# Hartley spectral mixing, an AFNO layer, and top-4 mixture of experts

A Trainium2 kernel in Tile, and a series of changes to it. Each change is traced through the code, then its result is given.

The kernel runs in four stages whose own pools open and close one after another, with `modes` and `wraw` kept over the first two and `const` and the DRAM tile `o1d` throughout. The first two stages turn each batch of `x` into 20 by 20 modes with the `fwd1` and `fwd2` matmuls, blur them over the batch into `xs`, mix channels mode by mode and leave the result in `ot`. The third stage computes group-norm statistics from `ot`, scales it, and sends a 32 by 32 spectrum through `w1` and Gelu to `o1d`. The last stage rebuilds a map per batch from `bm` and `inv1`, computes pixels, features and a top-4 gate, and accumulates two shared and four selected experts into `h` before storing it. Matmul results land in PSUM and are read out by ScalarE and VectorE, and the semaphore waits are derived from which tiles each instruction reads and writes.

## The inputs

The reference program's inputs, by name, type and shape:

~~~text
x: float32 [16, 64, 128, 128]
L0_conv_w1: float32 [64, 64, 20, 20]
L1_conv_gn1_w: float32 [64]
L1_conv_gn1_b: float32 [64]
L1_conv_afno_w1: float32 [2, 4, 16, 16]
L1_conv_afno_b1: float32 [2, 4, 16]
L1_conv_afno_w2: float32 [2, 4, 16, 16]
L1_conv_afno_b2: float32 [2, 4, 16]
L1_conv_gn2_w: float32 [64]
L1_conv_gn2_b: float32 [64]
L1_conv_fe_w: float32 [64, 64]
L1_conv_fe_b: float32 [64]
L1_conv_g1_w: float32 [128, 64]
L1_conv_g1_b: float32 [128]
L1_conv_bn1_g: float32 [128]
L1_conv_bn1_b: float32 [128]
L1_conv_bn1_rm: float32 [128]
L1_conv_bn1_rv: float32 [128]
L1_conv_ca_w1: float32 [8, 128]
L1_conv_ca_b1: float32 [8]
L1_conv_ca_w2: float32 [128, 8]
L1_conv_ca_b2: float32 [128]
L1_conv_g2_w: float32 [64, 128]
L1_conv_g2_b: float32 [64]
L1_conv_bn2_g: float32 [64]
L1_conv_bn2_b: float32 [64]
L1_conv_bn2_rm: float32 [64]
L1_conv_bn2_rv: float32 [64]
L1_conv_g3_w: float32 [16, 64]
L1_conv_g3_b: float32 [16]
L1_conv_shared_w: float32 [2, 64, 64]
L1_conv_shared_b: float32 [2, 64]
L1_conv_expert_w: float32 [16, 64, 64]
L1_conv_expert_b: float32 [16, 64]
~~~

## The kernel

This version passes the check below.

~~~python
import math
from contextlib import ExitStack
import numpy as np
import concourse.bass as bass
import concourse.tile as tile
from concourse import mybir
from concourse._compat import with_exitstack
F32 = mybir.dt.float32
AF = mybir.ActivationFunctionType
ALU = mybir.AluOpType
AX = mybir.AxisListType
PSUM = bass.MemoryType.PSUM
DRAM = bass.MemoryType.DRAM
NB, C, N = 16, 64, 128
K = 20
NM = K * K
CH = 100
MD = 32
NE, TOPK = 16, 4
EPS = 1e-5
KR, KC = 116, 105
NCH = 8
CT = 1024
(V_B1, V_FEB, V_GN2W, V_GN2B, V_G1B, V_BN1G, V_BN1B, V_BN1M, V_BN1V, V_CAB1, V_CAB2,
 V_G2B, V_BN2G, V_BN2B, V_BN2M, V_BN2V, V_SHB, V_EXB) = list(range(17)) + [18]
V_N = V_EXB + NE
def blur_matrix(n):
    x = np.arange(-4, 5, dtype=np.float32)
    k = np.exp(np.float32(-0.5) * x ** 2)
    k = (k / k.sum()).astype(np.float64)
    m = np.zeros((n, n))
    for i in range(n):
        for t in range(9):
            m[i, min(max(i + t - 4, 0), n - 1)] += k[t]
    return m
def constant_tables():
    th = 2 * np.pi / N
    n, k20, m32 = np.arange(N), np.arange(K), np.arange(MD)
    mask = (np.abs(np.fft.fftfreq(N)) <= 0.25).astype(np.float64)
    blur = blur_matrix(N)
    ang = th * np.outer(n, k20)
    fwd1 = np.stack([np.cos(ang), np.sin(ang)], -1).reshape(N, 2 * K)
    fwd2 = np.zeros((N, K, 2, K))
    for k1 in range(K):
        ph = ang + th * (k1 + k20)[None, :]
        fwd2[:, k1, 0] = 0.5 * (np.cos(ang) - np.sin(ph))
        fwd2[:, k1, 1] = 0.5 * (-np.sin(ang) - np.cos(ph))
    e = np.exp(1j * th * np.outer(n, np.arange(K + 1)))
    e1, e2 = blur @ e, mask[:, None] * (blur @ e)
    a32 = th * np.outer(m32, n)
    inv1, inv2 = np.zeros((KR, N)), np.zeros((KC, N))
    inv1[:32], inv1[32:64] = np.cos(a32), -np.sin(a32)
    inv1[64:85], inv1[96:116] = e1.real.T, -e1.imag.T[1:]
    cj = np.where(m32 == 0, 1.0, 2.0)[:, None] / N
    inv2[:32], inv2[32:64] = cj * np.cos(a32), -cj * np.sin(a32)
    inv2[64:85], inv2[85:105] = e2.real.T, -e2.imag.T[1:]
    inv1 = inv1.reshape(KR, 2, N // 2).transpose(0, 2, 1).reshape(KR, N)
    fm = np.exp(-1j * th * np.outer(m32, n))
    p1, q1, p2, q2 = fm @ e1, fm @ e1.conj(), fm @ e2, fm @ e2.conj()
    spec = np.zeros((K, K, MD, MD), complex)
    f1 = np.concatenate([e1.real, e1.imag[:, 1:]], 1)
    f2 = np.concatenate([e2.real, e2.imag[:, 1:], np.ones((N, 1))], 1)
    r1, r2 = np.linalg.qr(f1, mode="r"), np.linalg.qr(f2, mode="r")
    m1, m2 = e1.mean(0), e2.mean(0)
    mean, dev = np.zeros((K, K)), np.zeros((41 * 42, K, K))
    for k2 in range(K):
        for k1 in range(K):
            spec[k2, k1] = 0.5 * (
                np.outer(p1[:, k1], p2[:, k2]) + np.outer(q1[:, k1], q2[:, k2])
                + 1j * np.outer(p1[:, k1 + 1], p2[:, k2 + 1])
                - 1j * np.outer(q1[:, k1 + 1], q2[:, k2 + 1])
            )
            mean[k2, k1] = (m1[k1] * m2[k2] + 1j * m1[k1 + 1] * m2[k2 + 1]).real
            z = np.zeros((41, 42))
            z[k1, k2] += 1
            if k1 and k2:
                z[20 + k1, 20 + k2] -= 1
            z[k1 + 1, 21 + k2] -= 1
            z[21 + k1, k2 + 1] -= 1
            z[0, 41] -= mean[k2, k1]
            dev[:, k2, k1] = (r1 @ z @ r2.T).ravel()
    spec = spec.reshape(NM, MD * MD) / N
    spec = np.stack([spec.real, spec.imag], 1)
    dev = np.linalg.qr(dev.reshape(41 * 42, NM), mode="r") / N
    def chunked(a):
        a = a.reshape(4, CH, -1)
        return a.transpose(1, 0, 2)
    sel = np.zeros((CH, 12, 52))
    for v, (part, loc) in enumerate(SEL):
        for k1 in range(K):
            if part != "prev":
                sel[loc * K + k1, 2 * v, k1] = 1
                if k1:
                    sel[loc * K + k1, 2 * v + 1, 32 + k1 - 1] = -1
            if part != "this":
                lp = loc if part == "prev" else loc - 1
                sel[lp * K + k1, 2 * v, 32 + k1] = 1
                sel[lp * K + k1, 2 * v + 1, k1 + 1] = 1
    half = np.arange(128) % 64
    grp = (half[:, None] // 8 == half[None, :] // 8) / 16.0
    e_, f_ = np.meshgrid(np.arange(NE), np.arange(NE), indexing="ij")
    lower = np.broadcast_to((f_ < e_).reshape(1, NE * NE), (128, NE * NE))
    ranks = np.broadcast_to(np.repeat(np.arange(TOPK), NE)[None], (128, TOPK * NE))
    out = {
        "fwd1": fwd1,
        "fwd2": fwd2.reshape(N, 2 * NM),
        "inv1": inv1,
        "inv2": inv2,
        "spec": chunked(spec.reshape(NM, 2 * MD * MD)),
        "dev": chunked(dev.T.copy()),
        "mean": chunked(np.repeat(mean.reshape(NM, 1), 128, 1)),
        "blurc": blur_matrix(C).T * 2.0 ** -14,
        "sel": sel.reshape(CH, 12 * 52),
        "grp": grp,
        "lower": lower,
        "ranks": ranks,
    }
    return {k: np.ascontiguousarray(v, dtype=np.float32) for k, v in out.items()}
SEL = [("both", 1), ("both", 2), ("both", 3), ("both", 4), ("this", 0), ("prev", 4)]
def sel_terms(col):
    j2, t = (col, 0) if col < 21 else (col - 20, 1)
    if j2 % 5:
        return [(j2 // 5, 2 * (j2 % 5 - 1) + t)]
    terms = []
    if j2 < K:
        terms.append((j2 // 5, 8 + t))
    if j2:
        terms.append((j2 // 5 - 1, 10 + t))
    return terms
@with_exitstack
def hartley_afno_moe_kernel(ctx: ExitStack, tc: tile.TileContext, a: dict, out: bass.AP):
    nc = tc.nc
    P = 128
    const = ctx.enter_context(tc.tile_pool(name="const", bufs=1))
    dram = ctx.enter_context(tc.tile_pool(name="dram", bufs=1, space=DRAM))
    def load(pool, name, shape, eng=None):
        t = pool.tile(shape, F32, name=name + "_sb", tag=name)
        src = a[name]
        if len(shape) == 3 and len(src.shape) == 2:
            src = src.rearrange("p (a b) -> p a b", b=shape[2])
        (eng or nc.sync).dma_start(t, src)
        return t
    ot = const.tile([CH, 4, NB * C], F32, name="ot")
    st = const.tile([P, NB * C], F32, name="st")
    o1d = dram.tile([NB, P, MD * MD], F32, name="o1d")
    with tc.tile_pool(name="modes", bufs=1) as mp, tc.tile_pool(name="wraw", bufs=5) as wrp:
        xs = mp.tile([P, NB, NM], F32, name="xs")
        gb = blur_matrix(NB)
        with tc.tile_pool(name="f_x", bufs=6) as xp, tc.tile_pool(name="f_t", bufs=2) as tp, \
                tc.tile_pool(name="f_c", bufs=1) as fc, \
                tc.tile_pool(name="f_p1", bufs=4, space=PSUM) as pp1, \
                tc.tile_pool(name="f_p2", bufs=2, space=PSUM) as pp2:
            fwd1 = load(fc, "fwd1", [P, 2 * K], nc.gpsimd)
            fwd2 = load(fc, "fwd2", [P, 2 * K, K], nc.gpsimd)
            seen = set()
            for b in range(NB):
                t1 = tp.tile([P, 2 * K, 2, C], F32, name="t1")
                for c0 in range(0, C, 16):
                    xt = xp.tile([P, 16, N], F32, name="xt")
                    nc.sync.dma_start(xt, a["x"][b, :, c0:c0 + 16])
                    for g in range(2):
                        ps = pp1.tile([P, 8, 2 * K], F32, name="ps1")
                        for i in range(8):
                            nc.tensor.matmul(ps[:, i, :], lhsT=xt[:, g * 8 + i, :], rhs=fwd1,
                                             start=True, stop=True)
                        cs = slice(c0 + g * 8, c0 + g * 8 + 8)
                        src = ps.rearrange("p c j -> p j c")
                        nc.vector.tensor_copy(t1[:, :, 0, cs], src)
                        nc.scalar.copy(t1[:, :, 1, cs], src)
                ps = pp2.tile([P, K, K], F32, name="ps2")
                for k1 in range(K):
                    for t in range(2):
                        j = 2 * k1 + t
                        nc.tensor.matmul(ps[:, k1, :], lhsT=t1[:, j].rearrange("p d c -> p (d c)"),
                                         rhs=fwd2[:, j, :], start=(t == 0), stop=(t == 1))
                xm = tp.tile([P, K, K], F32, name="xm")
                nc.scalar.copy(xm[0:C], ps[0:C])
                up = slice(C, P)
                nc.scalar.copy(xm[up, 0:1, 0:1], ps[up, 0:1, 0:1])
                nc.scalar.copy(xm[up, 0:1, 1:K], ps[up, 0:1, K - 1:0:-1])
                nc.scalar.copy(xm[up, 1:K, 0:1], ps[up, K - 1:0:-1, 0:1])
                nc.scalar.copy(xm[up, 1:K, 1:K], ps[up, K - 1:0:-1, K - 1:0:-1])
                xf = xm.rearrange("p a b -> p (a b)")
                for bo in range(NB):
                    g = float(gb[bo, b])
                    if g == 0.0:
                        continue
                    if bo in seen:
                        nc.vector.scalar_tensor_tensor(xs[:, bo, :], xf, g, xs[:, bo, :],
                                                       ALU.mult, ALU.add)
                    else:
                        nc.vector.tensor_scalar(xs[:, bo, :], xf, g, None, ALU.mult)
                        seen.add(bo)
        with tc.tile_pool(name="m_o", bufs=1) as op, tc.tile_pool(name="m_w", bufs=2) as wp, \
                tc.tile_pool(name="m_p", bufs=3, space=PSUM) as pp, \
                tc.tile_pool(name="m_p2", bufs=2, space=PSUM) as pp2:
            sgn = op.tile([P, 1], F32, name="sgn")
            nc.vector.memset(sgn[0:C], 1.0)
            nc.vector.memset(sgn[C:P], -1.0)
            blurc = load(op, "blurc", [C, C], nc.gpsimd)
            om = op.tile([C, NB, NM], F32, name="om")
            omk = om.rearrange("o b (k2 k1) -> o k1 k2 b", k1=K)
            def raw(k1):
                t = wrp.tile([P, K, C], F32, name="wraw")
                for h in range(2):
                    nc.sync.dma_start(t[h * C:(h + 1) * C], a["w"][k1])
                return t
            def mix(k1, mine, other):
                w = wp.tile([P, K, C], F32, name="wmix")
                nc.vector.scalar_tensor_tensor(w[:, 0], other[:, 0], sgn, mine[:, 0],
                                               ALU.mult, ALU.add)
                nc.vector.scalar_tensor_tensor(w[:, 1:K], other[:, K - 1:0:-1], sgn, mine[:, 1:K],
                                               ALU.mult, ALU.add)
                ps = pp.tile([C, K, NB], F32, name="psm")
                for k2 in range(K):
                    nc.tensor.matmul(ps[:, k2, :], lhsT=w[:, k2, :], rhs=xs[:, :, k1 * K + k2],
                                     start=True, stop=True)
                nc.scalar.copy(omk[:, k1], ps)
            for k1 in range(K // 2 + 1):
                kn = (-k1) % K
                mine = raw(k1)
                if kn == k1:
                    mix(k1, mine, mine)
                else:
                    other = raw(kn)
                    mix(k1, mine, other)
                    mix(kn, other, mine)
            for ch in range(4):
                for b0 in range(0, NB, 8):
                    ps = pp2.tile([CH, 8, C], F32, name="pst")
                    for i in range(8):
                        nc.tensor.matmul(ps[:, i, :], lhsT=om[:, b0 + i, ch * CH:(ch + 1) * CH],
                                         rhs=blurc, start=True, stop=True)
                    dst = ot[:, ch, b0 * C:(b0 + 8) * C]
                    src = ps.rearrange("p b c -> p (b c)")
                    if b0:
                        nc.scalar.copy(dst, src)
                    else:
                        nc.vector.tensor_copy(dst, src)
    with tc.tile_pool(name="s_c", bufs=1) as sc, tc.tile_pool(name="s_w", bufs=2) as sw, \
            tc.tile_pool(name="s_p1", bufs=3, space=PSUM) as pp1, \
            tc.tile_pool(name="s_p2", bufs=2, space=PSUM) as pp2, \
            tc.tile_pool(name="s_p3", bufs=2, space=PSUM) as pp3:
        dev = load(sc, "dev", [CH, 4, NM])
        mean = load(sc, "mean", [CH, 4, P])
        gn1 = load(sc, "gn1", [P, 2, C])
        w1 = load(sc, "w1", [P, P])
        vec = load(const, "vec", [P, V_N])
        spec = load(sc, "spec", [CH, 4, 2 * MD * MD])
        nc.scalar.mul(w1[C:P, 0:C], w1[C:P, 0:C], -1.0)
        ones = sc.tile([P, P], F32, name="ones")
        nc.vector.memset(ones, 1.0)
        mhalf = const.tile([P, NB * 8], F32, name="mhalf")
        nc.vector.memset(mhalf, -0.5)
        dc = sc.tile([1, 1], F32, name="dc")
        nc.vector.memset(dc, float(N))
        mu = sc.tile([P, NB * C], F32, name="mu")
        va = sc.tile([P, NB * C], F32, name="va")
        for h in range(2):
            cols = slice(h * 512, (h + 1) * 512)
            sq = sw.tile([CH, 4, 512], F32, name="sq")
            for rc in range(4):
                ps = pp1.tile([P, 512], F32, name="psd")
                for kc in range(4):
                    nc.tensor.matmul(ps[:CH], lhsT=dev[:, kc, rc * CH:(rc + 1) * CH],
                                     rhs=ot[:, kc, cols], start=(kc == 0), stop=(kc == 3))
                nc.scalar.activation(sq[:, rc], ps[:CH], AF.Square)
            psm = pp1.tile([P, 512], F32, name="psd")
            psv = pp1.tile([P, 512], F32, name="psd")
            for kc in range(4):
                nc.tensor.matmul(psm, lhsT=mean[:, kc, :], rhs=ot[:, kc, cols],
                                 start=(kc == 0), stop=(kc == 3))
            nc.vector.tensor_copy(mu[:, cols], psm)
            for rc in range(4):
                nc.tensor.matmul(psv, lhsT=ones[:CH], rhs=sq[:, rc], start=(rc == 0), stop=(rc == 3))
            nc.vector.tensor_copy(va[:, cols], psv)
        G = NB * 8
        grouped = lambda t: t.rearrange("p (g i) -> p g i", i=8)
        over = lambda t: t.unsqueeze(2).to_broadcast([P, G, 8])
        gm = sc.tile([P, G], F32, name="gm")
        nc.vector.tensor_reduce(gm, grouped(mu), AX.X, ALU.add)
        nc.vector.tensor_scalar(gm, gm, 0.125, None, ALU.mult)
        d = sc.tile([P, NB * C], F32, name="d")
        nc.vector.tensor_tensor(grouped(d), grouped(mu), over(gm), ALU.subtract)
        nc.vector.tensor_tensor(d, d, d, ALU.mult)
        nc.vector.tensor_tensor(d, d, va, ALU.add)
        gv = sc.tile([P, G], F32, name="gv")
        nc.vector.tensor_reduce(gv, grouped(d), AX.X, ALU.add)
        nc.vector.tensor_scalar(gv, gv, 0.125, EPS, ALU.mult, ALU.add)
        nc.gpsimd.tensor_tensor(gv, gv, mhalf, ALU.pow)
        by_c = lambda t: t.rearrange("p (b c) -> p b c", c=C)
        of_c = lambda i: gn1[:, i].unsqueeze(1).to_broadcast([P, NB, C])
        s1 = sc.tile([P, NB * C], F32, name="s1")
        nc.vector.tensor_copy(grouped(s1), over(gv))
        nc.vector.tensor_tensor(by_c(s1), by_c(s1), of_c(0), ALU.mult)
        nc.vector.tensor_scalar(st, s1, 1.0, None, ALU.add)
        sh = sc.tile([1, NB * C], F32, name="sh")
        nc.vector.tensor_tensor(grouped(sh), grouped(s1[0:1]),
                                gm[0:1].unsqueeze(2).to_broadcast([1, G, 8]), ALU.mult)
        nc.vector.tensor_tensor(by_c(st[0:1]), gn1[0:1, 1].unsqueeze(1).to_broadcast([1, NB, C]),
                                by_c(sh), ALU.subtract)
        ots = sc.tile([CH, 4, NB * C], F32, name="ots")
        for kc in range(4):
            nc.vector.tensor_tensor(ots[:, kc], ot[:, kc], s1[:CH], ALU.mult)
        for b in range(NB):
            xk = sw.tile([P, MD * MD], F32, name="xk")
            o1 = sw.tile([P, MD * MD], F32, name="o1")
            bc = slice(b * C, (b + 1) * C)
            for n in range(2):
                cols = slice(n * 512, (n + 1) * 512)
                ps = pp2.tile([P, 512], F32, name="psx")
                for ri in range(2):
                    dst = ps[ri * C:(ri + 1) * C]
                    for kc in range(4):
                        nc.tensor.matmul(
                            dst, lhsT=ots[:, kc, bc],
                            rhs=spec[:, kc, ri * 1024 + n * 512:ri * 1024 + (n + 1) * 512],
                            start=(kc == 0), stop=(kc == 3))
                        if kc == 0 and ri == 0 and n == 0:
                            nc.tensor.matmul(dst[:, 0:1], lhsT=st[0:1, bc], rhs=dc,
                                             start=False, stop=False)
                nc.vector.tensor_copy(xk[:, cols], ps)
                ps = pp3.tile([P, 512], F32, name="pso")
                nc.tensor.matmul(ps, lhsT=w1, rhs=xk[:, cols], start=True, stop=True)
                nc.scalar.activation(o1[:, cols], ps, AF.Gelu, bias=vec[:, V_B1:V_B1 + 1])
            nc.sync.dma_start(o1d[b], o1)
    with ExitStack() as s3:
        pool = lambda name, bufs, **kw: s3.enter_context(tc.tile_pool(name=name, bufs=bufs, **kw))
        kp, smp = pool("k", 1), pool("small", 2)
        sp, up_, hpp, fp, gp, selp = (pool(n, q) for n, q in (
            ("spc", 1), ("u", 1), ("hp", 10), ("feats", 1), ("g", 3), ("selw", 1)))
        ps1 = pool("ps1", 3, space=PSUM)
        ps2 = pool("ps2", 2, space=PSUM)
        ps3 = pool("ps3", 1, space=PSUM)
        v2 = load(kp, "v2", [P, 2, C])
        b2 = load(kp, "b2", [C, 2, C])
        sel = load(kp, "sel", [CH, 12, 52])
        inv1 = load(kp, "inv1", [KR, N])
        inv2 = load(kp, "inv2", [KC, N])
        grp = load(kp, "grp", [P, P])
        few = load(kp, "few", [P, P])
        shw = load(kp, "shw", [P, 2, P])
        exw = load(kp, "exw", [P, C, NE])
        g1w = load(kp, "g1w", [P, P])
        ca1 = load(kp, "ca1", [P, 8])
        ca2 = load(kp, "ca2", [8, P])
        g2w = load(kp, "g2w", [P, C])
        g3w = load(kp, "g3w", [C, NE])
        g3b = load(kp, "g3b", [P, NE])
        lower = load(kp, "lower", [P, NE, NE])
        ranks = load(kp, "ranks", [P, TOPK, NE])
        nc.scalar.mul(v2[C:P, 1], v2[C:P, 1], -1.0)
        nc.scalar.mul(b2[32:64, 1], b2[32:64, 1], -1.0)
        root_e = kp.tile([P, TOPK], F32, name="root_e")
        nc.vector.memset(root_e, math.exp(0.5))
        col = lambda i, p=P: vec[0:p, i:i + 1]
        def folded(rows, i_b, i_g, i_b2, i_m, i_v, extra, tag):
            sc_ = kp.tile([P, 1], F32, name="bns" + tag)
            sf_ = kp.tile([P, 1], F32, name="bnf" + tag)
            s_, f_ = sc_[0:rows], sf_[0:rows]
            nc.vector.tensor_scalar(s_, col(i_v, rows), EPS, None, ALU.add)
            nc.gpsimd.tensor_tensor(s_, s_, mhalf[0:rows, 0:1], ALU.pow)
            nc.vector.tensor_tensor(s_, s_, col(i_g, rows), ALU.mult)
            nc.vector.tensor_tensor(f_, col(i_b, rows), col(i_m, rows), ALU.subtract)
            nc.vector.tensor_tensor(f_, f_, s_, ALU.mult)
            nc.vector.tensor_tensor(f_, f_, col(i_b2, rows), ALU.add)
            nc.vector.tensor_scalar(s_, s_, extra, None, ALU.mult)
            return s_, f_
        bn1s, bn1f = folded(P, V_G1B, V_BN1G, V_BN1B, V_BN1M, V_BN1V, 1.0 / (N * N), "1")
        bn2s, bn2f = folded(C, V_G2B, V_BN2G, V_BN2B, V_BN2M, V_BN2V, 0.5, "2")
        wsel = [kp.tile([P, TOPK, P], F32, name=f"wsel{i}") for i in range(2)]
        for t in wsel:
            nc.gpsimd.memset(t, 0.0)
        bm = kp.tile([P, C, KC], F32, name="bm")
        nc.gpsimd.memset(bm, 0.0)
        def spectrum(b):
            s = sp.tile([P, 2, MD * MD], F32, name="s")
            nc.sync.dma_start(s[0:C, 0], o1d[b, 0:C])
            nc.sync.dma_start(s[0:C, 1], o1d[b, C:P])
            nc.sync.dma_start(s[C:P, 0], o1d[b, C:P])
            nc.sync.dma_start(s[C:P, 1], o1d[b, 0:C])
            nc.gpsimd.tensor_scalar(s[C:P, 0], s[C:P, 0], -1.0, None, ALU.mult)
            sk = s.rearrange("p r (k j) -> p j (r k)", j=MD)
            for j0 in range(0, MD, 4):
                ps = ps1.tile([P, 4, 2, C], F32, name="pa")
                for i in range(4):
                    nc.tensor.matmul(ps[0:C, i].rearrange("p r c -> p (r c)"),
                                     lhsT=sk[:, j0 + i, :], rhs=v2.rearrange("p r c -> p (r c)"),
                                     start=True, stop=True)
                for ri in range(2):
                    q0 = ri * MD + j0
                    nc.vector.tensor_tensor(
                        bm[0:C, :, q0:q0 + 4].rearrange("p c j -> p j c"), ps[0:C, :, ri, :],
                        b2[:, ri].unsqueeze(1).to_broadcast([C, 4, C]), ALU.add)
            nc.vector.scalar_tensor_tensor(bm[0:1, :, 0], st[0:1, b * C:(b + 1) * C], float(N),
                                           bm[0:1, :, 0], ALU.mult, ALU.add)
            for q0 in range(0, 41, 8):
                nq = min(8, 41 - q0)
                ps = ps1.tile([P, 8, C], F32, name="pa")
                for i in range(nq):
                    terms = sel_terms(q0 + i)
                    for n, (ch, v) in enumerate(terms):
                        nc.tensor.matmul(ps[C:KR, i, :], lhsT=sel[:, v, :],
                                         rhs=ot[:, ch, b * C:(b + 1) * C],
                                         start=(n == 0), stop=(n == len(terms) - 1))
                nc.vector.tensor_tensor(
                    bm[C:KR, :, 64 + q0:64 + q0 + nq].rearrange("p c j -> p j c"),
                    ps[C:KR, 0:nq, :],
                    st[C:KR, b * C:(b + 1) * C].unsqueeze(1).to_broadcast([KR - C, nq, C]),
                    ALU.mult)
            u = up_.tile([P, N, C], F32, name="u")
            for c0 in range(0, C, 4):
                ps = ps1.tile([P, 4, N], F32, name="pa")
                for i in range(4):
                    nc.tensor.matmul(ps[0:KC, i, :], lhsT=bm[0:KR, c0 + i, :], rhs=inv1,
                                     start=True, stop=True)
                dst = u[0:KC, :, c0:c0 + 4].rearrange("p n c -> p c n")
                if c0 % 8:
                    nc.scalar.copy(dst, ps[0:KC])
                else:
                    nc.vector.tensor_copy(dst, ps[0:KC])
            return u
        def pixels(u, i, stats):
            h = hpp.tile([P, CT], F32, name="h")
            for q in range(2):
                ps = ps1.tile([P, 512], F32, name="pa")
                for r in range(4):
                    row = i * 8 + q * 4 + r
                    nc.tensor.matmul(ps[:, r * N:(r + 1) * N],
                                     lhsT=u[0:KC, 2 * row:2 * row + 2, :].rearrange("p h c -> p (h c)"),
                                     rhs=inv2, start=True, stop=True)
                nc.vector.bn_stats(stats[:, 2 * i + q, :], ps)
                nc.scalar.copy(h[:, q * 512:(q + 1) * 512], ps)
            return h
        def norm2(stats):
            mv = smp.tile([P, 2], F32, name="mv")
            nc.vector.bn_aggr(mv, stats)
            gmp = ps3.tile([P, 16], F32, name="pg")
            nc.tensor.matmul(gmp[:, 0:1], lhsT=grp, rhs=mv[:, 0:1], start=True, stop=True)
            w = smp.tile([P, 5], F32, name="n2")
            m, d, q, s, t = (w[:, i:i + 1] for i in range(5))
            nc.vector.tensor_copy(m, gmp[:, 0:1])
            nc.vector.tensor_tensor(d, mv[:, 0:1], m, ALU.subtract)
            nc.vector.scalar_tensor_tensor(q, d, d, mv[:, 1:2], ALU.mult, ALU.add)
            gvp = ps3.tile([P, 16], F32, name="pg")
            nc.tensor.matmul(gvp[:, 0:1], lhsT=grp, rhs=q, start=True, stop=True)
            nc.vector.tensor_scalar(s, gvp[:, 0:1], EPS, None, ALU.add)
            nc.gpsimd.tensor_tensor(s, s, mhalf[:, 0:1], ALU.pow)
            nc.vector.tensor_tensor(s, s, col(V_GN2W), ALU.mult)
            nc.vector.tensor_tensor(t, m, s, ALU.mult)
            nc.vector.tensor_tensor(t, col(V_GN2B), t, ALU.subtract)
            fs = smp.tile([P, P], F32, name="fs")
            nc.vector.tensor_scalar(fs, few, s, None, ALU.mult)
            fbp = ps3.tile([P, 16], F32, name="pg")
            nc.tensor.matmul(fbp[:, 0:1], lhsT=few, rhs=t, start=True, stop=True)
            fb = smp.tile([P, 1], F32, name="fb")
            nc.vector.tensor_tensor(fb, fbp[:, 0:1], col(V_FEB), ALU.add)
            return fs, fb
        def features(hs, fs, fb):
            f = fp.tile([P, NCH, CT], F32, name="f")
            sums = smp.tile([P, NCH], F32, name="sums")
            for i in range(NCH):
                ps = ps2.tile([P, CT], F32, name="pe")
                for q in range(2):
                    nc.tensor.matmul(ps[:, q * 512:(q + 1) * 512], lhsT=fs,
                                     rhs=hs[i][:, q * 512:(q + 1) * 512], start=True, stop=True)
                nc.scalar.activation(f[:, i], ps, AF.Gelu, bias=fb, accum_out=sums[:, i:i + 1])
            return f, sums
        def gate(b, sums):
            gs = smp.tile([P, 1], F32, name="gs")
            nc.vector.tensor_reduce(gs, sums, AX.X, ALU.add)
            z = ps3.tile([P, 16], F32, name="pg")
            nc.tensor.matmul(z[:, 0:1], lhsT=g1w, rhs=gs, start=True, stop=True)
            h1 = smp.tile([P, 1], F32, name="h1")
            nc.scalar.activation(h1, z[:, 0:1], AF.Gelu, bias=bn1f, scale=bn1s)
            z = ps3.tile([P, 16], F32, name="pg")
            nc.tensor.matmul(z[0:8, 0:1], lhsT=ca1, rhs=h1, start=True, stop=True)
            c1 = smp.tile([8, 1], F32, name="c1")
            nc.scalar.activation(c1, z[0:8, 0:1], AF.Gelu, bias=col(V_CAB1, 8))
            z = ps3.tile([P, 16], F32, name="pg")
            nc.tensor.matmul(z[:, 0:1], lhsT=ca2, rhs=c1, start=True, stop=True)
            th = smp.tile([P, 1], F32, name="th")
            nc.scalar.activation(th, z[:, 0:1], AF.Tanh, bias=col(V_CAB2))
            hs = smp.tile([P, 1], F32, name="hs")
            nc.vector.scalar_tensor_tensor(hs, th, 1.0, h1, ALU.add, ALU.mult)
            z = ps3.tile([P, 16], F32, name="pg")
            nc.tensor.matmul(z[0:C, 0:1], lhsT=g2w, rhs=hs, start=True, stop=True)
            h2 = smp.tile([C, P], F32, name="h2")
            nc.scalar.activation(h2, z[0:C, 0:1].to_broadcast([C, P]), AF.Gelu, bias=bn2f, scale=bn2s)
            z = ps3.tile([P, 16], F32, name="pg")
            nc.tensor.matmul(z, lhsT=h2, rhs=g3w, start=True, stop=True)
            sco = smp.tile([P, NE], F32, name="sco")
            nc.vector.tensor_tensor(sco, z, g3b, ALU.add)
            s_f = sco.unsqueeze(1).to_broadcast([P, NE, NE])
            s_e = sco.unsqueeze(2).to_broadcast([P, NE, NE])
            gt = smp.tile([P, NE, NE], F32, name="gt")
            eq = smp.tile([P, NE, NE], F32, name="eq")
            nc.vector.tensor_tensor(gt, s_f, s_e, ALU.is_gt)
            nc.vector.tensor_tensor(eq, s_f, s_e, ALU.is_equal)
            nc.vector.tensor_tensor(eq, eq, lower, ALU.mult)
            nc.vector.tensor_tensor(gt, gt, eq, ALU.add)
            rank = smp.tile([P, NE], F32, name="rank")
            nc.vector.tensor_reduce(rank, gt, AX.X, ALU.add)
            oh = smp.tile([P, TOPK, NE], F32, name="oh")
            nc.vector.tensor_tensor(oh, rank.unsqueeze(1).to_broadcast([P, TOPK, NE]), ranks,
                                    ALU.is_equal)
            tmp = smp.tile([P, TOPK, NE], F32, name="tmp")
            nc.vector.tensor_tensor(tmp, oh, sco.unsqueeze(1).to_broadcast([P, TOPK, NE]), ALU.mult)
            wt = smp.tile([P, TOPK], F32, name="wt")
            nc.vector.tensor_reduce(wt, tmp, AX.X, ALU.add)
            dv = smp.tile([P, TOPK], F32, name="dv")
            nc.vector.tensor_scalar(dv, wt, wt[:, 0:1], None, ALU.subtract)
            nc.gpsimd.tensor_tensor(dv, root_e, dv, ALU.pow)
            den = smp.tile([P, 1], F32, name="den")
            nc.vector.tensor_reduce(den, dv, AX.X, ALU.add)
            nc.vector.reciprocal(den, den)
            wt2 = smp.tile([P, TOPK], F32, name="wt2")
            nc.vector.tensor_scalar(wt2, dv, den, None, ALU.mult)
            ws = wsel[b % 2]
            wl = selp.tile([P, TOPK, C], F32, name="wl")
            for k in range(TOPK):
                pr = selp.tile([P, C, NE], F32, name="pr", bufs=2)
                nc.gpsimd.tensor_tensor(pr, exw, oh[:, k].unsqueeze(1).to_broadcast([P, C, NE]),
                                        ALU.mult)
                nc.vector.tensor_reduce(wl[:, k], pr, AX.X, ALU.add)
            nc.vector.tensor_copy(ws[0:C, :, 0:C], wl[0:C])
            nc.vector.tensor_copy(ws[C:P, :, C:P], wl[C:P])
            tmp = smp.tile([P, TOPK, NE], F32, name="tmp")
            nc.vector.tensor_tensor(
                tmp, oh, vec[:, V_EXB:V_EXB + NE].unsqueeze(1).to_broadcast([P, TOPK, NE]), ALU.mult)
            eb = smp.tile([P, TOPK], F32, name="eb")
            nc.vector.tensor_reduce(eb, tmp, AX.X, ALU.add)
            return ws, eb, wt2
        def experts(b, i, f, h, ws, eb, wt):
            for k in range(2 + TOPK):
                w = shw[:, k] if k < 2 else ws[:, k - 2]
                bias = col(V_SHB + k) if k < 2 else eb[:, k - 2:k - 1]
                share = 0.5 if k < 2 else wt[:, k - 2:k - 1]
                ps = ps2.tile([P, CT], F32, name="pe")
                for q in range(2):
                    nc.tensor.matmul(ps[:, q * 512:(q + 1) * 512], lhsT=w,
                                     rhs=f[:, i, q * 512:(q + 1) * 512], start=True, stop=True)
                g = gp.tile([P, CT], F32, name="g")
                nc.scalar.activation(g, ps, AF.Gelu, bias=bias)
                nc.vector.scalar_tensor_tensor(h, g, share, h, ALU.mult, ALU.add)
            for half in range(2):
                r0 = half * 64 + i * 8
                nc.sync.dma_start(out[b, :, r0:r0 + 8, :].rearrange("c n m -> c (n m)"),
                                  h[half * C:(half + 1) * C])
        u = spectrum(0)
        stats = smp.tile([P, 2 * NCH, 6], F32, name="stats")
        hs = [pixels(u, i, stats) for i in range(NCH)]
        for b in range(NB):
            fs, fb = norm2(stats)
            f, sums = features(hs, fs, fb)
            if b + 1 < NB:
                u = spectrum(b + 1)
                stats = smp.tile([P, 2 * NCH, 6], F32, name="stats")
            ws, eb, wt = gate(b, sums)
            hn = []
            for i in range(NCH):
                experts(b, i, f, hs[i], ws, eb, wt)
                if b + 1 < NB:
                    hn.append(pixels(u, i, stats))
            hs = hn
def laid_out(i):
    p = {k[len("L1_conv_"):]: np.asarray(v) for k, v in i.items() if k.startswith("L1_conv_")}
    f32 = np.float32
    def diagonal(blocks):
        n = sum(len(b) for b in blocks)
        m, at = np.zeros((n, n), f32), 0
        for b in blocks:
            m[at:at + len(b), at:at + len(b)] = b
            at += len(b)
        return m
    twice = lambda v: np.concatenate([v, v])
    w1, v2 = ([diagonal(w[j]) for j in range(2)] for w in (p["afno_w1"], p["afno_w2"]))
    b1, b2 = p["afno_b1"].reshape(2, C), p["afno_b2"].reshape(2, C)
    vec = np.zeros((128, V_N), f32)
    for at, v in (
        (V_B1, b1.reshape(-1)), (V_FEB, twice(p["fe_b"])), (V_GN2W, twice(p["gn2_w"])),
        (V_GN2B, twice(p["gn2_b"])), (V_G1B, p["g1_b"]), (V_BN1G, p["bn1_g"]), (V_BN1B, p["bn1_b"]),
        (V_BN1M, p["bn1_rm"]), (V_BN1V, p["bn1_rv"]), (V_CAB1, p["ca_b1"]), (V_CAB2, p["ca_b2"]),
        (V_G2B, p["g2_b"]), (V_BN2G, p["bn2_g"]), (V_BN2B, p["bn2_b"]), (V_BN2M, p["bn2_rm"]),
        (V_BN2V, p["bn2_rv"]), (V_SHB, twice(p["shared_b"][0])), (V_SHB + 1, twice(p["shared_b"][1])),
    ):
        vec[:len(v), at] = v
    vec[:, V_EXB:] = np.concatenate([p["expert_b"].T, p["expert_b"].T])
    rows = lambda v, n=128: np.broadcast_to(v.reshape(1, -1), (n, v.size))
    both = np.stack([b2[0], b2[1]]), np.stack([b2[1], b2[0]])
    exw = p["expert_w"].transpose(2, 1, 0)
    return {
        "x": np.asarray(i["x"]).transpose(0, 2, 1, 3),
        "w": np.asarray(i["L0_conv_w1"]).transpose(2, 0, 3, 1),
        "gn1": np.concatenate([rows(p["gn1_w"]), rows(p["gn1_b"])], 1),
        "w1": np.block([[w1[0], w1[1]], [w1[1], w1[0]]]),
        "v2": np.block([[v2[0], v2[1]], [v2[1], v2[0]]]),
        "b2": np.concatenate([rows(both[0], 32), rows(both[1], 32)]),
        "vec": vec,
        "few": diagonal([p["fe_w"].T] * 2),
        "shw": np.concatenate([diagonal([w.T] * 2) for w in p["shared_w"]], 1),
        "exw": np.concatenate([exw, exw]).reshape(128, C * NE),
        "g1w": twice(p["g1_w"].T),
        "ca1": p["ca_w1"].T,
        "ca2": p["ca_w2"].T,
        "g2w": p["g2_w"].T,
        "g3w": p["g3_w"].T,
        "g3b": rows(p["g3_b"]),
    }
def kernel(**inputs):
    import concourse.bacc as _bacc
    from concourse.bass_utils import run_bass_kernel_spmd as _run
    nc = _bacc.Bacc("TRN2", target_bir_lowering=False, num_devices=1)
    arrays, args = {}, {}
    for name, v in (laid_out(inputs) | constant_tables()).items():
        v = np.ascontiguousarray(v)
        if v.ndim == 3 and name in ("spec", "dev", "mean"):
            v = v.reshape(v.shape[0], -1)
        arrays[f"in_{name}_dram"] = v
        args[name] = nc.dram_tensor(f"in_{name}_dram", v.shape, mybir.dt.from_np(v.dtype),
                                    kind="ExternalInput").ap()
    out = nc.dram_tensor("out_0_dram", (NB, C, N, N), F32, kind="ExternalOutput").ap()
    with tile.TileContext(nc) as tc:
        hartley_afno_moe_kernel(tc, args, out)
    r = _run(nc, [arrays], core_ids=[0])
    return r.results[0]["out_0_dram"]
~~~

## The check

Each version is built for the chip and then run in the instruction-level simulator with its race detector on. The run must end, and the outputs must be finite and agree with the reference within bounds. A version can fail by a data race (a PSUM bank conflict among them), a semaphore race, a deadlock, NaN or inf, wrong values, a read of memory that it has not written, or a refusal by the build. The simulator fills memory that was never written with NaN and refuses most reads of bytes that still belong to an earlier tile. Tile gives a tile its slot at its first write; tiles of one tag take their slots in the order in which the code first writes them, while other ready work may be reordered; a deadlock over slots is found when the kernel is built.

## Change 1, to the kernel above

~~~diff
--- before.py
+++ after.py
@@ -157,7 +157,7 @@
                 t1 = tp.tile([P, 2 * K, 2, C], F32, name="t1")
                 for c0 in range(0, C, 16):
                     xt = xp.tile([P, 16, N], F32, name="xt")
-                    nc.sync.dma_start(xt, a["x"][b, :, c0:c0 + 16])
+                    nc.sync.dma_start(xt, a["x"][b, c0:c0 + 16].rearrange("c n m -> n c m"))
                     for g in range(2):
                         ps = pp1.tile([P, 8, 2 * K], F32, name="ps1")
                         for i in range(8):
@@ -590,7 +590,7 @@
     both = np.stack([b2[0], b2[1]]), np.stack([b2[1], b2[0]])
     exw = p["expert_w"].transpose(2, 1, 0)
     return {
-        "x": np.asarray(i["x"]).transpose(0, 2, 1, 3),
+        "x": np.asarray(i["x"]),
         "w": np.asarray(i["L0_conv_w1"]).transpose(2, 0, 3, 1),
         "gn1": np.concatenate([rows(p["gn1_w"]), rows(p["gn1_b"])], 1),
         "w1": np.block([[w1[0], w1[1]], [w1[1], w1[0]]]),
~~~

The change passes `x` to the device in its original axis order and moves the swap of channel and row axes into the source access pattern of the `xt` load. Two things are to be checked: whether each `xt[n, c, m]` receives the element that the host transpose used to place there, and whether the rearranged DRAM pattern forms a DMA with contiguous last-dim runs and an allowed descriptor count.

The transposed array was indexed `[b, n, c, m]`, so `xt[n, c, m]` received `x[b, c0 + c, n, m]`. Now `a["x"][b, c0:c0 + 16]` is `[16, 128, 128]` in the order c, n, m, and `rearrange("c n m -> n c m")` makes it `[128, 16, 128]`. Index (n, c, m) of that view is again `x[b, c0 + c, n, m]`. Rows stay on the partitions and the tile keeps its shape, so the `fwd1` matmuls read the same values.

In DRAM the view steps 128 elements for n, 16,384 for c and 1 for m. The last dimension is contiguous: 128 floats, or 512 bytes, in 128 × 16 = 2,048 runs. Both sides have 128 as their slowest dimension, so by the Trainium skill's "DMA: Bandwidth & Descriptors" the copy spreads over 16 engines. Each gets about 128 descriptors, far under the 65,535 allowed on a sync-issued DMA. The destination's dim 0 is still the partition dimension, and the reordering lies wholly on the DRAM side, so the load is legal.

Verdict: it passes the check.

Result: the version passed the check.

## Change 2, on top of change 1

~~~diff
--- before.py
+++ after.py
@@ -327,8 +327,8 @@
     with ExitStack() as s3:
         pool = lambda name, bufs, **kw: s3.enter_context(tc.tile_pool(name=name, bufs=bufs, **kw))
         kp, smp = pool("k", 1), pool("small", 2)
-        sp, up_, hpp, fp, gp, selp = (pool(n, q) for n, q in (
-            ("spc", 1), ("u", 1), ("hp", 10), ("feats", 1), ("g", 3), ("selw", 1)))
+        sp, bp, up_, hpp, fp, gp, selp = (pool(n, q) for n, q in (
+            ("spc", 2), ("bmat", 1), ("u", 1), ("hp", 10), ("feats", 1), ("g", 3), ("selw", 1)))
         ps1 = pool("ps1", 3, space=PSUM)
         ps2 = pool("ps2", 2, space=PSUM)
         ps3 = pool("ps3", 1, space=PSUM)
@@ -371,8 +371,6 @@
         wsel = [kp.tile([P, TOPK, P], F32, name=f"wsel{i}") for i in range(2)]
         for t in wsel:
             nc.gpsimd.memset(t, 0.0)
-        bm = kp.tile([P, C, KC], F32, name="bm")
-        nc.gpsimd.memset(bm, 0.0)
         def spectrum(b):
             s = sp.tile([P, 2, MD * MD], F32, name="s")
             nc.sync.dma_start(s[0:C, 0], o1d[b, 0:C])
@@ -381,6 +379,7 @@
             nc.sync.dma_start(s[C:P, 1], o1d[b, 0:C])
             nc.gpsimd.tensor_scalar(s[C:P, 0], s[C:P, 0], -1.0, None, ALU.mult)
             sk = s.rearrange("p r (k j) -> p j (r k)", j=MD)
+            bm = bp.tile([P, C, KC], F32, name="bm")
             for j0 in range(0, MD, 4):
                 ps = ps1.tile([P, 4, 2, C], F32, name="pa")
                 for i in range(4):
~~~

The change allocates `bm` inside `spectrum` from a new one-buffer pool `bmat`, removes the single allocation of `bm` and its `memset`, and gives the `spc` pool two buffers. Two things are to be checked: whether every element of `bm[0:KR]` that the `inv1` matmuls read is written in the same call of `spectrum`, and whether the pools open in the last stage fit SBUF together.

In `spectrum` the `b2` additions write `bm[0:C]` in columns 0 to 63, and the `sel` results write `bm[C:KR]` in columns 64 to 104. The matmul operand `bm[0:KR, c0 + i, :]` reads all 116 rows and all 105 columns. Rows 0 to 63 of columns 64 to 104, and rows 64 to 115 of columns 0 to 63, had their zeros from the removed `memset`. They are now read unwritten, a fault that a run would meet.

The budget is met earlier, while the kernel is built. Before padding, `const` takes 20.6 KiB per partition, `k` without `bm` 17.1 and `small` 8.3, or 46 together. The stage then opens `spc` with two 8 KiB buffers (16), `bmat` (64 × 105 × 4 bytes, 26.25), `u` (32), `hp` (40), `feats` (32) and `g` (12). That is 204.3 KiB. `selw` needs 1 KiB for `wl` and two 4 KiB buffers for `pr`, bringing 213.3 KiB. The Trainium skill's "SBUF — State Buffer" gives about 208 KiB usable, so `selw` has no room.

Verdict: the build refuses it.

Result: the version was refused by the build.

~~~text
ValueError: Not enough space for pool "selw" with 9 kb per partition, max_allocated=0 in MemoryType.SB. There was 2.8125 kb per partition left
  Pool allocated at kernel.py:328
  line 623, in kernel: hartley_afno_moe_kernel(tc, args, out)
~~~

## Change 3, to the kernel above

~~~diff
--- before.py
+++ after.py
@@ -21,8 +21,9 @@
 KR, KC = 116, 105
 NCH = 8
 CT = 1024
-(V_B1, V_FEB, V_GN2W, V_GN2B, V_G1B, V_BN1G, V_BN1B, V_BN1M, V_BN1V, V_CAB1, V_CAB2,
- V_G2B, V_BN2G, V_BN2B, V_BN2M, V_BN2V, V_SHB, V_EXB) = list(range(17)) + [18]
+(V_FEB, V_GN2W, V_GN2B, V_G1B, V_BN1G, V_BN1B, V_BN1M, V_BN1V, V_CAB1, V_CAB2, V_G2B, V_BN2G,
+ V_BN2B, V_BN2M, V_BN2V) = range(15)
+V_B1, V_SHB, V_EXB = 15, 17, 19
 V_N = V_EXB + NE
 def blur_matrix(n):
     x = np.arange(-4, 5, dtype=np.float32)
~~~

The change renumbers the columns of `vec`: fifteen fields take 0 to 14, `V_B1` becomes 15, `V_SHB` 17 and `V_EXB` 19, so `V_N` grows by one. Two things are to be checked: whether no two fields share a column once `V_SHB + 1` and the `NE` columns from `V_EXB` are counted, and whether `laid_out` and every reader of `vec` follow the same numbering and width.

The first tuple has fifteen names for `range(15)`, `V_FEB` at 0 through `V_BN2V` at 14. `V_B1` is 15, and `V_SHB` and `V_SHB + 1` are 17 and 18. The experts take `V_EXB` to `V_EXB + NE - 1`, columns 19 to 34. No column appears twice, and column 16 keeps its zeros from `np.zeros((128, V_N), f32)`.

`laid_out` stores each field with `vec[:len(v), at] = v`, where `at` is the same constant that the device code uses. `vec[:, V_EXB:]` has 35 − 19 = 16 columns, the width of `p["expert_b"].T`. On the device `load(const, "vec", [P, V_N])` takes a `[128, 35]` array into a `[128, 35]` tile. The readers go through the names: `vec[:, V_B1:V_B1 + 1]`, `col(V_SHB + k)` for `k` of 0 and 1, `vec[:, V_EXB:V_EXB + NE]`, and `col(...)` for the rest. The tile grows from 136 to 140 bytes per partition, while the pools open in the last stage come to 205.3 KiB before padding, out of about 208, so the pools still fit and every operand holds its old values.

Verdict: it passes the check.

Result: the version passed the check.

## Change 4, on top of change 3

~~~diff
--- before.py
+++ after.py
@@ -158,7 +158,7 @@
                 t1 = tp.tile([P, 2 * K, 2, C], F32, name="t1")
                 for c0 in range(0, C, 16):
                     xt = xp.tile([P, 16, N], F32, name="xt")
-                    nc.sync.dma_start(xt, a["x"][b, :, c0:c0 + 16])
+                    nc.sync.dma_start(xt, a["x"][b, c0:c0 + 16].rearrange("c n m -> n c m"))
                     for g in range(2):
                         ps = pp1.tile([P, 8, 2 * K], F32, name="ps1")
                         for i in range(8):
@@ -591,7 +591,7 @@
     both = np.stack([b2[0], b2[1]]), np.stack([b2[1], b2[0]])
     exw = p["expert_w"].transpose(2, 1, 0)
     return {
-        "x": np.asarray(i["x"]).transpose(0, 2, 1, 3),
+        "x": np.asarray(i["x"]),
         "w": np.asarray(i["L0_conv_w1"]).transpose(2, 0, 3, 1),
         "gn1": np.concatenate([rows(p["gn1_w"]), rows(p["gn1_b"])], 1),
         "w1": np.block([[w1[0], w1[1]], [w1[1], w1[0]]]),
~~~

The change drops the host transpose of `x` and has the `xt` load read a channel slice of `a["x"]` viewed as `n c m`. Two things are to be checked: whether the view puts row `n` on the partitions of `xt` with channels and columns in the order the `fwd1` matmuls expect, and whether the `xt` load is the only consumer of the layout of `x`.

The `fwd1` matmul takes `lhsT=xt[:, g * 8 + i, :]` and contracts over the partitions of `xt` against `fwd1`, whose partitions are the 128 rows n. So `xt` must have n on its partitions, then 16 channels, then the 128 columns m. `a["x"][b, c0:c0 + 16]` now has axes c, n, m of sizes 16, 128, 128, and the view puts n first: `[128, 16, 128]`. Channel `c0 + g * 8 + i` sits at index `g * 8 + i`, which is where `cs` in `t1` expects it, and m keeps step 1. Each run is 512 bytes, and each load has 2,048 of them with 128 as the outer dimension on both sides.

The line `nc.sync.dma_start(xt, ...)` is where `a["x"]` is read, 4 times for each of 16 batches, and it changes together with the host entry. The DRAM tensor takes `v.shape`, now `(16, 64, 128, 128)`, and the reshape in `kernel` touches only `spec`, `dev` and `mean`. Host layout and device view therefore agree, and `xt` holds the same elements.

Verdict: it passes the check.

Result: the version passed the check.
